# A change to a kernel

A Trainium2 kernel in raw Bass for eight cores. Each change is traced through the code before it is run; then its result is given, and at the end why.

## The inputs

From the reference program:

~~~python
kernel_name = 'mk_cond_resid_d1_seqx_r2_7c2c72'
_drawn_inputs = setup_inputs
def setup_inputs(seed: int=0):
    np.random.seed(seed)
    _w = jnp.asarray
    def _rec_inputs():
        import jax
        import jax.numpy as jnp
        _rk = jax.random.key(seed)
        x = 7.22e-05 + 1 * jax.random.normal(jax.random.fold_in(_rk, 1), (32, 512, 512), jnp.float32)
        _lenS = 512 - jax.random.randint(jax.random.fold_in(_rk, 7), (32,), 0, max(1, 512 // 4) + 1, jnp.int32)
        _lenS2 = 512 - jax.random.randint(jax.random.fold_in(_rk, 8), (32,), 0, max(1, 512 // 4) + 1, jnp.int32)
        cond_512 = 0.0061147 + 1.02565 * jax.random.normal(jax.random.fold_in(_rk, 11), (32, 256), jnp.float32)
        return (x, cond_512)
    x, cond_512 = _rec_inputs()
    def _L0_cond_setup():
        import jax, jax.numpy as jnp
        import numpy as np
        import math
        HEAD_NUM = 16
        EPS = 1e-08
        def modulated_linear(x, s, aff_w, aff_b, w, b):
            style = s @ aff_w.T + aff_b
            w_mod = w[None, :, :] * style[:, None, :]
            demod = jax.lax.rsqrt(jnp.sum(w_mod * w_mod, axis=2) + EPS)
            w_mod = w_mod * demod[:, :, None]
            return jnp.einsum('bni,boi->bno', x, w_mod) + b
        key = jax.random.key(seed)
        ks = jax.random.split(key, 6)
        B, N, F, S = (8, 512, 512, 256)
        return {'x': jax.random.normal(ks[0], (B, N, F), dtype=jnp.float32), 's': jax.random.normal(ks[1], (B, S), dtype=jnp.float32), 'k_aff_w': jax.random.normal(ks[2], (F, S), dtype=jnp.float32) * 0.02, 'k_aff_b': jnp.ones((F,), dtype=jnp.float32), 'k_w': jax.random.normal(ks[3], (F, F), dtype=jnp.float32) * 0.02, 'k_b': jnp.zeros((F,), dtype=jnp.float32), 'o_aff_w': jax.random.normal(ks[4], (F, S), dtype=jnp.float32) * 0.02, 'o_aff_b': jnp.ones((F,), dtype=jnp.float32), 'o_w': jax.random.normal(ks[5], (F, F), dtype=jnp.float32) * 0.02, 'o_b': jnp.zeros((F,), dtype=jnp.float32)}
    _L0_cond_all = _L0_cond_setup()
    _L0_cond_in = {k: v for k, v in _L0_cond_all.items() if k in ('k_aff_w', 'k_aff_b', 'k_w', 'k_b', 'o_aff_w', 'o_aff_b', 'o_w', 'o_b')}
    del _L0_cond_all
    return {'x': x, 'cond_512': cond_512, 'L0_cond_k_aff_w': _L0_cond_in['k_aff_w'], 'L0_cond_k_aff_b': _L0_cond_in['k_aff_b'], 'L0_cond_k_w': _L0_cond_in['k_w'], 'L0_cond_k_b': _L0_cond_in['k_b'], 'L0_cond_o_aff_w': _L0_cond_in['o_aff_w'], 'L0_cond_o_aff_b': _L0_cond_in['o_aff_b'], 'L0_cond_o_w': _L0_cond_in['o_w'], 'L0_cond_o_b': _L0_cond_in['o_b']}
def setup_inputs(seed=0):
    import zlib
    import numpy as np
    out = dict(_drawn_inputs(seed))
    spreads = {'L0_cond_k_aff_b': (1.0, 0.2),
     'L0_cond_k_b': (0.0, 0.1),
     'L0_cond_o_aff_b': (1.0, 0.2),
     'L0_cond_o_b': (0.0, 0.1)}
    factors = {}
    for name, (base, spread) in spreads.items():
        noise = np.random.default_rng([zlib.crc32(name.encode()), seed]).standard_normal(out[name].shape)
        drawn = base * np.exp(spread * noise) if base else spread * noise
        out[name] = jnp.asarray(drawn.astype(out[name].dtype))
    for name, factor in factors.items():
        out[name] = (out[name] * factor).astype(out[name].dtype)
    return out
~~~

## The kernel

This version passes the check below. Parts that the changes do not touch are left out, as marked.

~~~python
from contextlib import ExitStack
import concourse.bass as bass
from concourse import mybir
from concourse.alu_op_type import AluOpType as ALU
F32 = mybir.dt.float32
F32R = mybir.dt.float32r
ACT = mybir.ActivationFunctionType
AX_X = mybir.AxisListType.X
P = 128
CORES = 8
B = 32 // CORES
N, F, S = 512, 512, 256
H, D = 16, 32
C = F // P
SC = S // P
HC = H // C
G = N // P
Q = 4
QT = P // Q
PAIRS = QT // 2
OCT = QT // 8
BLK = 2 * H
NQ = B * Q
SCALE = float(D) ** -0.5
EPS = 1e-8
DMA = 16
AFF_BK, AFF_BO, BIAS_O = (C * n for n in range(3))
BIAS_K = 3 * C
COND = BIAS_K + H
PAIR_MASK = COND + SC * 32
PART = PAIR_MASK + 2
IDENT = PART + B
CONSTS = IDENT + P
HALF = P // 2
ITEMS = [("k", b, c, None) for b in range(B) for c in range(C)]
ITEMS += [("o", b, c, None) for b in range(B - 1) for c in range(C)]
ITEMS += [("o", B - 1, c, half) for half in range(2) for c in range(C)]
FIRST_O = B * C
LAST_O = FIRST_O + (B - 1) * C
ROUNDS = NQ // 2
FILLS = [[5, 6, 7], [8, 9], [10, 11], [12, 13], [14, 15, 16], [17, 18, 19], [20, 21, 22], [23, 24, 25]]
AFTER = FILLS[-1][-1] + 1
SPLITS = {3: 0, 5: 1}
def in_other_bank(p):
    return 2 <= p < C or p >= AFTER and (p - AFTER) % 4 >= 2
def in_front(p):
    return max((o for o in range(p) if (in_other_bank(o), o % 2) == (in_other_bank(p), p % 2)), default=None)
def place_of(c, hh):
    return C * hh + c
def build(nc, x, consts_in, turn_in, k_aff_t, k_w_t, o_aff_t, o_w_t, out):
# ... lines 51 to 53 left out
    with ExitStack() as ctx:
        def sb(name, shape, dtype=F32):
            return ctx.enter_context(nc.sbuf_tensor(name, shape, dtype))
        consts = sb("consts", [P, CONSTS])
# ... lines 58 to 65 left out
        demod_k = sb("demod_k", [P, H, B])
# ... lines 67 to 69 left out
        small = sb("small", [P, 1])
        xs = sb("xs", [P, B, C, N])
        split = sb("split", [P, 2, 2, C, N], F32R)
        kt = sb("kt", [P, 2, P, H])
        kd = sb("kd", [P, G, 2 * PAIRS, BLK])
        vs = sb("vs", [P, Q * OCT, P])
        ex = sb("ex", [P, 2, 512])
# ... lines 77 to 90 left out
        oc_last = oc[:, :, :, :].rearrange("p g c t -> p (g c t)").rearrange("p (s g c t) -> p s g c t", s=2, g=G, c=C)
        ident = consts[:, IDENT:IDENT + P]
        cond = consts[:, COND:COND + SC * 32].rearrange("p (k b) -> p k b", k=SC)
        part = consts[:, PART:PART + B]
        pair_mask = consts[:, PAIR_MASK:PAIR_MASK + 2]
        names = """
            consts_loaded turn_loaded aff_o_loaded wo_loaded zeroed
            style_k_ps style_o_ps var_k_ps turned_k_ps var_o_ps wk_squared wo_squared wo_hi wo_lo
            padded parts_ps parts_out factors_k factors_o root_k root_o split_hi split_lo proj_ps
            wk_act wk_pool half_ps kt_act kt_dve kd_dve kd_act kd_landed s_ps v_ps
            max_ready shifted exp_ready sum_ready inv_ready inv_masked
            prob_ready turned pt_act pt_dve pt_pool vs_ready av_ps ot_ready x_biased o_out stored""".split()
        s = {name: ctx.enter_context(nc.semaphore(name)) for name in names}
        def sems(name, count):
            return [ctx.enter_context(nc.semaphore(f"{name}{n}")) for n in range(count)]
        aff_k_loaded = sems("aff_k_loaded", 2)
        wk_loaded = sems("wk_loaded", C)
        x0_loaded = sems("x0_loaded", C)
        x_loaded = sems("x_loaded", B)
        oc_landed = sems("oc_landed", B + 1)
        oc_pool = sems("oc_pool", B + 1)
        def bank_pair(name):
            return ctx.enter_context(nc.psum_tensor(name, [P, 2, 512], F32))
        ps_p = bank_pair("ps_p")
        ps_s = bank_pair("ps_s")
        ps_v = bank_pair("ps_v")
        ps_a = bank_pair("ps_a")
        REGROUP = [(hh, g) for g in range(G) for hh in range(HC)]
        OF_POOL = [hg for n, hg in enumerate(REGROUP) if n in (3, 6, 9, 11, 13, 15)]
        OF_SP = [hg for hg in REGROUP if hg not in OF_POOL]
        def by_group(tile):
            return tile.rearrange("p (g t) -> p g t", g=G)
        def half_of(tile, half):
            return by_group(tile)[:, :, HALF * half:HALF * half + HALF]
        def kd_dma(eng, r, g):
            rows, slot, k = slice(32 * g, 32 * g + 32), 2 * r // Q % 2, 2 * r % Q
            return eng.dma_start(kd[rows, g, :, :].rearrange("p n f -> p (n f)"),
                                 kt[rows, slot, QT * k:QT * k + 2 * QT, :].rearrange("p t h -> p (t h)"))
        def oc_dma(eng, b, hh, g):
            return eng.dma_start(oc[32 * hh:32 * hh + 32, g, :, :], ot[32 * g:32 * g + 32, b % 2, HC * hh:HC * hh + HC, :])
        def oc_last_dma(eng, half, hh, g):
            return eng.dma_start(oc_last[32 * hh:32 * hh + 32, half, g, :, :],
                                 ot_last[32 * g:32 * g + 32, half, HC * hh:HC * hh + HC, :])
        def operand(b, i, half):
            return oc[:, :, i, :] if half is None else oc_last[:, half, :, i, :]
        def bank_of(p):
            return (ps_a if in_other_bank(p) else ps_p)[:, p % 2, :]
        def late_bank(p):
            return (ps_v if p < 2 else ps_s)[:, p % 2, :]
        block = ctx.enter_context(nc.Block())
        @block.sync
        def _(sp):
            def load():
                affine = k_aff_t.rearrange("(k p) i -> p k i", p=P)
                sp.dma_start(aff_k[:, :, 0:F // 2], affine[:, :, 0:F // 2]).then_inc(aff_k_loaded[0], DMA)
                sp.dma_start(consts[:, :], consts_in).then_inc(s["consts_loaded"], DMA)
                for c in range(2):
                    sp.dma_start(wk[:, c, :], wk_v[c]).then_inc(wk_loaded[c], DMA)
                    sp.dma_start(xs[:, 0, c, :], x_v[0, c]).then_inc(x0_loaded[c], DMA)
                sp.dma_start(aff_k[:, :, F // 2:F], affine[:, :, F // 2:F]).then_inc(aff_k_loaded[1], DMA)
                for c in range(2, C):
                    sp.dma_start(wk[:, c, :], wk_v[c]).then_inc(wk_loaded[c], DMA)
                for c in range(2, C):
                    sp.dma_start(xs[:, 0, c, :], x_v[0, c]).then_inc(x0_loaded[c], DMA)
                sp.dma_start(to_group[:, :, :], turn_in).then_inc(s["turn_loaded"], DMA)
                sp.wait_ge(s["half_ps"], 2)
                sp.dma_start(xs[:, 1, :, :], x_v[1].rearrange("c p n -> p c n")).then_inc(x_loaded[1], DMA)
                sp.wait_ge(s["proj_ps"], 1)
                sp.dma_start(wo_t[:, :, :], o_w_t.rearrange("(c p) o -> p c o", p=P)).then_inc(s["wo_loaded"], DMA)
                sp.dma_start(aff_o[:, :, :], o_aff_t.rearrange("(k p) i -> p k i", p=P)).then_inc(s["aff_o_loaded"], DMA)
            def load_x(b):
                sp.dma_start(xs[:, b, :, :], x_v[b].rearrange("c p n -> p c n")).then_inc(x_loaded[b], DMA)
            def diagonal(r):
                sp.wait_ge(s["kt_act"], C * (2 * r // Q) + C)
                if r == 1:
                    sp.wait_ge(s["kt_dve"], C)
                sp.wait_ge(s["s_ps"], 2 * r)
                for g in range(G):
                    kd_dma(sp, r, g).then_inc(s["kd_landed"], DMA)
            def regroup_out(b):
                sp.wait_ge(s["ot_ready"], Q * b + Q)
                if b == 0:
                    sp.wait_ge(s["wo_lo"], C)
                    sp.wait_ge(s["wo_squared"], C)
                else:
                    sp.wait_ge(s["split_lo"], C * b)
                for hh, g in OF_SP:
                    oc_dma(sp, b, hh, g).then_inc(oc_landed[b], DMA)
            def regroup_last(half):
                sp.wait_ge(s["ot_ready"], NQ - 2 + 2 * half)
                if half == 0:
                    sp.wait_ge(s["split_lo"], C * (B - 1))
                for hh, g in OF_SP:
                    oc_last_dma(sp, half, hh, g).then_inc(oc_landed[B - 1 + half], DMA)
            def store(b, c):
                done = C * b + c + 1 if b < B - 1 else C * B + c + 1
                sp.wait_ge(s["o_out"], done)
                sp.dma_start(out_v[b, c], xs[:, b, c, :]).then_inc(s["stored"], DMA)
            load()
            sp.wait_ge(s["s_ps"], 1)
            load_x(2)
            diagonal(1)
# ... lines 193 to 208 left out
            store(1, C - 1)
            regroup_last(1)
            for b in range(2, B):
                for c in range(C):
                    store(b, c)
            sp.wait_ge(s["stored"], B * C * DMA)
        @block.tensor
        def _(pe):
            def warm_up(bank, count):
                pe.wait_ge(s["padded"], 1)
                zeros = ex[:, 0, 0:2 * P]
                for _ in range(count):
                    nc.tensor.matmul(bank[:, 0:2 * P], zeros[:, 0:P], zeros, start=True, stop=True)
            def style_k(bank, half):
                if half == 0:
                    pe.wait_ge(s["consts_loaded"], DMA)
                pe.wait_ge(aff_k_loaded[half], DMA)
                for c in range(2 * half, 2 * half + 2):
                    for k in range(SC):
                        last = nc.tensor.matmul(bank[:, B * c:B * c + B], aff_k[:, k, P * c:P * c + P],
                                                cond[:, k, 0:B], start=(k == 0), stop=(k == SC - 1))
                last.then_inc(s["style_k_ps"], 1)
            def style_o(bank):
                pe.wait_ge(s["aff_o_loaded"], DMA)
                for c in range(C):
                    for k in range(SC):
                        last = nc.tensor.matmul(bank[:, B * c:B * c + B], aff_o[:, k, P * c:P * c + P],
                                                cond[:, k, 0:B], start=(k == 0), stop=(k == SC - 1))
                last.then_inc(s["style_o_ps"], 1)
            def partial_rows(bank, chunks, columns, rows):
                for k in range(chunks):
                    last = nc.tensor.matmul(bank[32 * k:32 * k + 32, :], columns[:, k, :], rows[:, k, :],
                                            start=True, stop=True)
                last.then_inc(s["parts_ps"], 1)
            def sum_parts(n, chunks, rows, bank, done):
                pe.wait_ge(s["parts_out"], n)
                used = slice(0, 32 * chunks)
                for c in range(C):
                    last = nc.tensor.matmul(bank[:, B * c:B * c + B], rows[used, P * c:P * c + P], part[used, :],
                                            start=True, stop=True)
                last.then_inc(s[done], 1)
            def turn_variance(bank):
                pe.wait_ge(s["turn_loaded"], DMA)
                pe.wait_ge(s["factors_k"], 5)
                for hh in range(HC):
                    last = nc.tensor.matmul(bank[:, C * B * hh:C * B * hh + C * B], to_group[:, hh, :],
                                            var_k[:, :, :].rearrange("p c b -> p (c b)"), start=True, stop=True)
                last.then_inc(s["turned_k_ps"], 1)
            def bank_free(p):
                o = in_front(p)
                if p in (AFTER + 2, AFTER + 3):
                    pe.wait_ge(s["ot_ready"], NQ - 2 + p % 2 + 1)
                elif o < FIRST_O:
                    pe.wait_ge(s["kt_act"], o + 1)
                else:
                    pe.wait_ge(s["o_out"], o - FIRST_O + 1)
            def keys(p):
                _, b, c, _ = ITEMS[p]
                bank = bank_of(p)
                bank_free(p)
                if c == 0:
                    pe.wait_ge(s["wk_pool"], C * b)
                    pe.wait_ge(x_loaded[b], DMA)
                for hh in range(HC):
                    for i in range(C):
                        for g in range(G):
                            last = nc.tensor.matmul(bank[32 * g:32 * g + 32, P * hh:P * hh + P],
                                                    wk_of[:, b % 2, i, P * c + D * hh:P * c + D * hh + D],
                                                    xs[:, b, i, P * g:P * g + P], start=(i == 0), stop=(i == C - 1))
                last.then_inc(s["proj_ps"], 1)
            def first_keys(p, half):
                bank = bank_of(p) if half == 0 else late_bank(p)
                for hh in range(HC):
                    for i in range(2 * half, 2 * half + 2):
                        if p == 0 and hh == 0:
                            pe.wait_ge(s["wk_act"], i + 1)
                            pe.wait_ge(x0_loaded[i], DMA)
                        for g in range(G):
                            last = nc.tensor.matmul(bank[32 * g:32 * g + 32, P * hh:P * hh + P],
                                                    wk_of[:, 0, i, P * p + D * hh:P * p + D * hh + D],
                                                    xs[:, 0, i, P * g:P * g + P], start=(i % 2 == 0), stop=(i % 2 == 1))
                last.then_inc(s["half_ps" if half == 0 else "proj_ps"], 1)
            def outputs(p):
                _, b, c, half = ITEMS[p]
                bank = bank_of(p)
                if half is not None:
                    bank = bank[:, 0:G * HALF]
                operands = C * b + (C if half else 0)
                bank_free(p)
                for i in range(C):
                    if c == 0:
                        pe.wait_ge(s["split_lo"], operands + i + 1)
                        if b == 0:
                            pe.wait_ge(s["wo_lo"], i + 1)
                    for a, d in ((0, 0), (0, 1), (1, 0)):
                        moving = split[:, b % 2, d, i, :]
                        if half is not None:
                            moving = half_of(moving, half)
                        last = nc.tensor.matmul(bank, wo[:, a, i, P * c:P * c + P], moving,
                                                start=(i == 0 and a == d), stop=(i == C - 1 and a == 1))
                last.then_inc(s["proj_ps"], 1)
            def projection(p):
                if p < FIRST_O:
                    keys(p)
                else:
                    outputs(p)
            def scores(q):
                b, k = divmod(q, Q)
                if q < 2:
                    pe.wait_ge(s[("kd_dve", "kd_act")[q]], 1)
                else:
                    pe.wait_ge(s["kd_landed"], q // 2 * G * DMA)
                if q >= 2:
                    pe.wait_ge(s["shifted"], q - 1)
                for u in range(OCT):
                    for pair in range(4):
                        tok = QT * k + 8 * u + 2 * pair
                        last = nc.tensor.matmul(
                            ps_s[32 * pair:32 * pair + 32, q % 2, P * u:P * u + P],
                            kt[:, b % 2, tok:tok + 2, :].rearrange("p t h -> p (t h)"),
                            kd[:, :, PAIRS * (q % 2) + 4 * u + pair, :], start=True, stop=True)
                last.then_inc(s["s_ps"], 1)
            def values(q):
                b, k = divmod(q, Q)
                if q >= 2:
                    pe.wait_ge(s["vs_ready"], q - 1)
                for u in range(OCT):
                    tok = QT * k + 8 * u
                    last = nc.tensor.transpose(ps_v[:, q % 2, P * u:P * u + P],
                                               kt[:, b % 2, tok:tok + 8, :].rearrange("p t h -> p (t h)"), ident)
                last.then_inc(s["v_ps"], 1)
            def attention(q):
                k = q % Q
# ... lines 342 to 348 left out
                    pe.wait_ge(s["factors_o"], 3)
                for u in range(OCT):
                    for g in range(G):
                        last = nc.tensor.matmul(ps_a[32 * g:32 * g + 32, q % 2, P * u:P * u + P],
                                                vs[:, OCT * k + u, 32 * g:32 * g + 32], pt[:, q % 2, g, u, :],
                                                start=True, stop=True)
                last.then_inc(s["av_ps"], 1)
            warm_up(ps_s[:, 1, :], 7)
            style_k(ps_v[:, 0, :], 0)
            warm_up(ps_s[:, 1, :], 16)
            first_keys(0, 0)
            style_k(ps_v[:, 0, :], 1)
            first_keys(1, 0)
            pe.wait_ge(s["factors_k"], 4)
            pe.wait_ge(s["wk_squared"], C)
            partial_rows(ps_v[:, 1, :], C, style_sq[:, 0, :, :], wk_sq)
            first_keys(2, 0)
            sum_parts(1, C, ex[:, 0, :], ps_s[:, 0, :], "var_k_ps")
            first_keys(3, 0)
            turn_variance(ps_s[:, 1, :])
            first_keys(0, 1)
            first_keys(1, 1)
            first_keys(2, 1)
            pe.wait_ge(s["factors_k"], 9)
            first_keys(3, 1)
            keys(C)
            for r in range(ROUNDS):
                scores(2 * r)
                scores(2 * r + 1)
                values(2 * r)
                values(2 * r + 1)
                if r == 0:
                    style_o(ps_a[:, 0, :])
                    projection(FILLS[0][0])
# ... lines 383 to 399 left out
        def _(act):
            def wo_high(i):
                nc.scalar.activation(wo[:, 0, i, :], wo_t[:, i, :], ACT.Copy).then_inc(s["wo_hi"], 1)
            def scale_wk(i):
                act.wait_ge(wk_loaded[i], DMA)
                act.wait_ge(s["factors_k"], 1 + i // 2 * 2)
                nc.scalar.activation(wk_of[:, 0, i, :], wk[:, i, :], ACT.Copy,
                                     scale=style[:, 0, i, 0:1]).then_inc(s["wk_act"], 1)
            def split_high(b, i, half=None):
                dst = split[:, b % 2, 0, i, :]
                dst = by_group(dst) if half is None else half_of(dst, half)
                nc.scalar.activation(dst, operand(b, i, half), ACT.Copy,
                                     scale=style[:, 1, i, b:b + 1]).then_inc(s["split_hi"], 1)
            def slot_free(b):
                if b >= 2:
                    act.wait_ge(s["proj_ps"], FIRST_O + C * (b - 1))
            def split_out(b, i):
                if i == 0:
                    slot_free(b)
                    act.wait_ge(oc_landed[b], len(OF_SP) * DMA)
                    act.wait_ge(oc_pool[b], len(OF_POOL) * DMA)
                split_high(b, i)
            def split_last_out(half):
                b = B - 1
                if half == 0:
                    slot_free(b)
                act.wait_ge(oc_landed[b + half], len(OF_SP) * DMA)
                act.wait_ge(oc_pool[b + half], len(OF_POOL) * DMA)
                for i in range(C):
                    split_high(b, i, half)
            def keys_out(p):
                _, b, c, _ = ITEMS[p]
                if b == 0:
                    act.wait_ge(s["half_ps"], p + 1)
                else:
                    act.wait_ge(s["proj_ps"], p + 1)
                if b >= 2:
                    act.wait_ge(s["v_ps"], Q * (b - 1))
                for hh in range(HC):
                    n = place_of(c, hh)
                    last = nc.scalar.activation(kt[:, b % 2, :, n], bank_of(p)[:, P * hh:P * hh + P], ACT.Identity,
                                                bias=consts[:, BIAS_K + n:BIAS_K + n + 1],
                                                scale=demod_k[:, n, b:b + 1])
                last.then_inc(s["kt_act"], 1)
            def first_diagonal(q):
                act.wait_ge(s["zeroed"], 1)
                act.wait_ge(s["kt_dve"], C)
                for g in range(G):
                    rows = slice(32 * g, 32 * g + 32)
                    last = nc.scalar.activation(
                        kd[rows, g, PAIRS * q:PAIRS * q + PAIRS, :],
                        kt[rows, 0, QT * q:QT * q + QT, :].rearrange("p t h -> p (t h)").rearrange(
                            "p (n f) -> p n f", n=PAIRS), ACT.Copy)
                last.then_inc(s["kd_act"], 1)
            def load_sqrt():
                act.wait_ge(s["padded"], 1)
                nc.scalar.activation(small[:, :], ex[:, 0, 0:1], ACT.Sqrt)
            def load_exp():
                nc.scalar.activation(small[:, :], consts[:, BIAS_O:BIAS_O + 1], ACT.Exp)
            def parts_out(n, bank, rows):
                act.wait_ge(s["parts_ps"], n)
                nc.scalar.activation(rows, bank, ACT.Copy).then_inc(s["parts_out"], 1)
            def exps(q):
                act.wait_ge(s["shifted"], q + 1)
                nc.scalar.activation(ex[:, q % 2, :], ex[:, q % 2, :], ACT.Exp, scale=SCALE).then_inc(s["exp_ready"], 1)
            def spread(q):
                act.wait_ge(s["turned"], q + 1)
                if q == 0:
                    act.wait_ge(s["zeroed"], 2)
                if q >= 2:
                    act.wait_ge(s["av_ps"], q - 1)
                for pair in range(2):
                    rows = slice(32 * pair, 32 * pair + 32)
                    last = nc.scalar.activation(
                        pt[rows, q % 2, :, :, 32 * pair:32 * pair + 32].rearrange("p g u f -> p u g f"),
                        turned[rows, q % 2, :].rearrange("p (u g f) -> p u g f", u=OCT, g=G), ACT.Copy)
                last.then_inc(s["pt_act"], 1)
            def values_out(q):
                k = q % Q
                act.wait_ge(s["v_ps"], q + 1)
                if q >= Q:
                    act.wait_ge(s["av_ps"], q - Q + 1)
                nc.scalar.activation(vs[:, OCT * k:OCT * k + OCT, :],
                                     ps_v[:, q % 2, :].rearrange("p (u f) -> p u f", u=OCT),
                                     ACT.Copy).then_inc(s["vs_ready"], 1)
            def attention_out(q):
                b, k = divmod(q, Q)
                act.wait_ge(s["av_ps"], q + 1)
                if k == 0 and b >= 2:
                    act.wait_ge(oc_landed[b - 2], len(OF_SP) * DMA)
                    act.wait_ge(oc_pool[b - 2], len(OF_POOL) * DMA)
                if b < B - 1:
                    dst = ot[:, b % 2, :, QT * k:QT * k + QT]
# ... lines 493 to 497 left out
            load_sqrt()
            act.wait_ge(s["consts_loaded"], DMA)
            for i in range(C):
                scale_wk(i)
            parts_out(1, ps_v[:, 1, :], ex[:, 0, :])
            act.wait_ge(s["turned_k_ps"], 1)
            nc.scalar.activation(root_of_k[:, :, :].rearrange("p h b -> p (h b)"), ps_s[:, 1, 0:H * B],
                                 ACT.Sqrt).then_inc(s["root_k"], 1)
            load_exp()
            act.wait_ge(s["factors_k"], 9)
            for p in range(C):
                keys_out(p)
            first_diagonal(1)
            keys_out(C)
            for r in range(ROUNDS):
                q0, q1 = 2 * r, 2 * r + 1
                exps(q0)
                exps(q1)
                values_out(q0)
                values_out(q1)
# ... lines 518 to 529 left out
                if r == 1:
                    act.wait_ge(s["factors_o"], 3)
                    nc.scalar.activation(root_of_o[:, :, :], var_o[:, :, :], ACT.Sqrt).then_inc(s["root_o"], 1)
                    load_exp()
                if r in SPLITS:
# ... lines 535 to 539 left out
                if r == 0:
                    act.wait_ge(s["wo_loaded"], DMA)
                    for i in range(C):
                        wo_high(i)
# ... lines 544 to 548 left out
        def _(dve):
            def wo_low(i):
                dve.wait_ge(s["wo_hi"], i + 1)
                nc.vector.tensor_tensor(wo[:, 1, i, :], wo_t[:, i, :], wo[:, 0, i, :].bitcast(F32),
                                        ALU.subtract).then_inc(s["wo_lo"], 1)
            def split_low(b, i, half=None):
                high, low = split[:, b % 2, 0, i, :], split[:, b % 2, 1, i, :]
                high, low = (by_group(t) if half is None else half_of(t, half) for t in (high, low))
                dve.wait_ge(s["split_hi"], C * b + (C if half else 0) + i + 1)
                nc.vector.scalar_tensor_tensor(out=low, in0=operand(b, i, half), scalar=style[:, 1, i, b:b + 1],
                                               in1=high.bitcast(F32),
                                               op0=ALU.mult, op1=ALU.subtract).then_inc(s["split_lo"], 1)
            def styles(m, bank, chunks, done, n):
                bias = consts[:, (AFF_BK, AFF_BO)[m]:(AFF_BK, AFF_BO)[m] + C]
                cols = slice(B * chunks.start, B * chunks.stop)
                nc.vector.tensor_tensor(style[:, m, chunks, :], bank[:, cols].rearrange("p (c b) -> p c b", b=B),
                                        bias[:, chunks].unsqueeze(2).to_broadcast([P, chunks.stop - chunks.start, B]),
                                        ALU.add).then_inc(s[done], 1)
                dve.wait_ge(s[done], n)
                nc.vector.tensor_tensor(style_sq[:, m, chunks, 0:B], style[:, m, chunks, :], style[:, m, chunks, :],
                                        ALU.mult).then_inc(s[done], 1)
            def add_eps(var, bank, ready, done):
                dve.wait_ge(s[ready], 1)
                nc.vector.tensor_scalar(var, bank[:, 0:C * B].rearrange("p (c b) -> p c b", c=C),
                                        EPS, None, ALU.add).then_inc(s[done], 1)
            def inverse_root(var, tmp, res, root, done, n):
                dve.wait_ge(s[root], 1)
                nc.vector.reciprocal(res, tmp).then_inc(s[done], 1)
                dve.wait_ge(s[done], n + 1)
                nc.vector.tensor_tensor(tmp, res, res, ALU.mult).then_inc(s[done], 1)
                dve.wait_ge(s[done], n + 2)
                nc.vector.scalar_tensor_tensor(out=tmp, in0=tmp, scalar=-0.5, in1=var,
                                               op0=ALU.mult, op1=ALU.mult).then_inc(s[done], 1)
                dve.wait_ge(s[done], n + 3)
                nc.vector.scalar_tensor_tensor(out=res, in0=tmp, scalar=1.5, in1=res,
                                               op0=ALU.add, op1=ALU.mult).then_inc(s[done], 1)
            def first_keys_out(p):
                _, b, c, _ = ITEMS[p]
                dve.wait_ge(s["proj_ps"], p + 1)
                dve.wait_ge(s["kt_act"], p + 1)
                for hh in range(HC):
                    n = place_of(c, hh)
                    last = nc.vector.scalar_tensor_tensor(out=kt[:, 0, :, n], in0=late_bank(p)[:, P * hh:P * hh + P],
                                                          scalar=demod_k[:, n, b:b + 1], in1=kt[:, 0, :, n],
                                                          op0=ALU.mult, op1=ALU.add)
                last.then_inc(s["kt_dve"], 1)
            def first_diagonal(q):
                dve.wait_ge(s["zeroed"], 1)
                dve.wait_ge(s["kt_dve"], C)
                for g in range(G):
                    rows = slice(32 * g, 32 * g + 32)
                    last = nc.vector.tensor_copy(
                        kd[rows, g, PAIRS * q:PAIRS * q + PAIRS, :],
                        kt[rows, 0, QT * q:QT * q + QT, :].rearrange("p t h -> p (t h)").rearrange(
                            "p (n f) -> p n f", n=PAIRS))
                last.then_inc(s["kd_dve"], 1)
            def by_token(tile):
                return tile.rearrange("p (n j) -> p n j", j=H)
            def across(columns):
                return columns.unsqueeze(2).to_broadcast([P, 32, H])
            def maxima(q):
                r = q % 2
                dve.wait_ge(s["s_ps"], q + 1)
                nc.vector.tensor_reduce(mx[:, r, :], by_token(ps_s[:, r, :]), AX_X, ALU.max).then_inc(s["max_ready"], 1)
            def shift(q):
                r = q % 2
                if q >= 2:
                    dve.wait_ge(s["prob_ready"], q - 1)
                dve.wait_ge(s["max_ready"], q + 1)
                nc.vector.tensor_tensor(by_token(ex[:, r, :]), by_token(ps_s[:, r, :]), across(mx[:, r, :]),
                                        ALU.subtract).then_inc(s["shifted"], 1)
            def sums(q):
                r = q % 2
                dve.wait_ge(s["exp_ready"], q + 1)
                nc.vector.tensor_reduce(mx[:, r, :], by_token(ex[:, r, :]), AX_X, ALU.add).then_inc(s["sum_ready"], 1)
            def inverses(q):
                r = q % 2
                dve.wait_ge(s["sum_ready"], q + 1)
                nc.vector.reciprocal(inv[:, r, :], mx[:, r, :]).then_inc(s["inv_ready"], 1)
            def mask_inverses(q):
                pairs = inv[:, q % 2, :].rearrange("p (n t) -> p n t", t=2)
                dve.wait_ge(s["inv_ready"], q + 1)
                nc.vector.tensor_tensor(pairs, pairs, pair_mask.unsqueeze(1).to_broadcast([P, 16, 2]),
                                        ALU.mult).then_inc(s["inv_masked"], 1)
            def turn(q):
                r = q % 2
                dve.wait_ge(s["prob_ready"], q + 1)
                if q >= 2:
                    dve.wait_ge(s["pt_act"], q - 1)
                    dve.wait_ge(s["pt_pool"], q - 1)
                nc.vector.transpose(turned[:, r, :], prob[:, r, :]).then_inc(s["turned"], 1)
            def spread(q):
                dve.wait_ge(s["turned"], q + 1)
                if q == 0:
                    dve.wait_ge(s["zeroed"], 2)
                if q >= 2:
                    dve.wait_ge(s["av_ps"], q - 1)
                rows = slice(32 * 2, 32 * 2 + 32)
                nc.vector.tensor_copy(
                    pt[rows, q % 2, :, :, 32 * 2:32 * 2 + 32].rearrange("p g u f -> p u g f"),
                    turned[rows, q % 2, :].rearrange("p (u g f) -> p u g f", u=OCT, g=G)).then_inc(s["pt_dve"], 1)
            def finish(p):
                _, b, c, half = ITEMS[p]
                rows = xs[:, b, c, :]
                bank = bank_of(p)
                if half is not None:
                    rows, bank = half_of(rows, half), by_group(bank[:, 0:G * HALF])
                dve.wait_ge(s["proj_ps"], p + 1)
                dve.wait_ge(s["x_biased"], C * b + c + 1)
                nc.vector.scalar_tensor_tensor(out=rows, in0=bank, scalar=demod_o[:, c, b:b + 1], in1=rows,
                                               op0=ALU.mult, op1=ALU.add).then_inc(s["o_out"], 1)
            nc.vector.memset(ex[:, 0, 0:2 * P], 0.0).then_inc(s["padded"], 1)
            nc.vector.memset(style_sq[:, :, :, :], 0.0).then_inc(s["padded"], 1)
            dve.wait_ge(s["padded"], 2)
            dve.wait_ge(s["consts_loaded"], DMA)
            for half in range(2):
                dve.wait_ge(s["style_k_ps"], half + 1)
                styles(0, ps_v[:, 0, :], slice(2 * half, 2 * half + 2), "factors_k", 2 * half + 1)
            add_eps(var_k[:, :, :], ps_s[:, 0, :], "var_k_ps", "factors_k")
            inverse_root(ps_s[:, 1, 0:H * B].rearrange("p (h b) -> p h b", h=H), root_of_k[:, :, :], demod_k[:, :, :],
                         "root_k", "factors_k", 5)
            dve.wait_ge(s["factors_k"], 9)
            for p in range(C):
                first_keys_out(p)
            first_diagonal(0)
            for r in range(ROUNDS):
                q0, q1 = 2 * r, 2 * r + 1
                maxima(q0)
                shift(q0)
                maxima(q1)
                shift(q1)
                if r == 0:
# ... lines 681 to 722 left out
        def _(pool):
            def scale_wk(b, i):
                rows = style[:, 0, i, b:b + 1].to_broadcast([P, F])
                nc.gpsimd.tensor_tensor(wk_of[:, b % 2, i, :], wk[:, i, :], rows, ALU.mult).then_inc(s["wk_pool"], 1)
            def square(w_t, w_sq, i, done):
                nc.gpsimd.tensor_tensor(w_sq[:, i, :], w_t[:, i, :], w_t[:, i, :], ALU.mult).then_inc(s[done], 1)
            def normalize(q):
                r = q % 2
                pool.wait_ge(s["inv_masked"], q + 1)
                if q >= 2:
                    pool.wait_ge(s["turned"], q - 1)
                nc.gpsimd.tensor_tensor(prob[:, r, :].rearrange("p (n j) -> p n j", j=H),
                                        ex[:, r, :].rearrange("p (n j) -> p n j", j=H),
                                        inv[:, r, :].unsqueeze(2).to_broadcast([P, 32, H]),
                                        ALU.mult).then_inc(s["prob_ready"], 1)
            def spread(q):
                pool.wait_ge(s["prob_ready"], q // 2 * 2 + 2)
                pool.wait_ge(s["turned"], q + 1)
                if q >= 2:
                    pool.wait_ge(s["av_ps"], q - 1)
                rows = slice(32 * 3, 32 * 3 + 32)
                nc.gpsimd.tensor_copy(
                    pt[rows, q % 2, :, :, 32 * 3:32 * 3 + 32].rearrange("p g u f -> p u g f"),
                    turned[rows, q % 2, :].rearrange("p (u g f) -> p u g f", u=OCT, g=G)).then_inc(s["pt_pool"], 1)
            def regroup_out(b):
                pool.wait_ge(s["ot_ready"], Q * b + Q)
                if b == 0:
                    pool.wait_ge(s["wo_lo"], C)
                else:
                    pool.wait_ge(s["split_lo"], C * b)
                for hh, g in OF_POOL:
                    oc_dma(pool, b, hh, g).then_inc(oc_pool[b], DMA)
            def regroup_last(half):
                pool.wait_ge(s["ot_ready"], NQ - 2 + 2 * half)
                if half == 0:
                    pool.wait_ge(s["split_lo"], C * (B - 1))
                for hh, g in OF_POOL:
                    oc_last_dma(pool, half, hh, g).then_inc(oc_pool[B - 1 + half], DMA)
            def add_bias(b, c):
                rows = xs[:, b, c, :]
                pool.wait_ge(s["pt_pool"], 2 * (C * b + c) // 4 * 2 + 2)
                pool.wait_ge(s["proj_ps"], C * b + C)
                nc.gpsimd.tensor_tensor(rows, rows, consts[:, BIAS_O + c:BIAS_O + c + 1].to_broadcast([P, N]),
                                        ALU.add).then_inc(s["x_biased"], 1)
            nc.gpsimd.memset(kd[:, :, :, :], 0.0).then_inc(s["zeroed"], 1)
            for i in range(C):
                pool.wait_ge(wk_loaded[i], DMA)
                square(wk, wk_sq, i, "wk_squared")
            pool.wait_ge(s["factors_k"], 3)
            for i in range(C):
                scale_wk(1, i)
# ... lines 774 to 777 left out
            for r in range(ROUNDS):
# ... lines 779 to 786 left out
                if r < 2:
                    pool.wait_ge(s["pt_pool"], 2 * r + 2)
                    pool.wait_ge(s["proj_ps"], C * r + C)
                    for i in range(C):
                        scale_wk(r + 2, i)
# ... lines 792 to 796 left out
def kernel(x, cond_512, L0_cond_k_aff_w, L0_cond_k_aff_b, L0_cond_k_w, L0_cond_k_b,
# ... lines 798 to 801 left out
    def columns(v):
        return np.asarray(v).reshape(-1, P).T
# ... lines 804 to 808 left out
    bias_k = np.tile(np.asarray(L0_cond_k_b).reshape(C, HC, D).transpose(2, 1, 0).reshape(D, H), (G, 1))
# ... lines 810 to 818 left out
    for core in range(CORES):
# ... lines 820 to 822 left out
        consts = np.concatenate([columns(L0_cond_k_aff_b), columns(L0_cond_o_aff_b), columns(L0_cond_o_b),
                                 bias_k, cond_t.reshape(P, -1), pair_mask, part, np.eye(P, dtype=np.float32)], axis=1)
# ... lines 825 to 827 left out
    args = [nc.dram_tensor(f"in_{name}", a.shape, F32, kind="ExternalInput").ap() for name, a in per_core[0].items()]
    out = nc.dram_tensor("out", (B, F, N), F32, kind="ExternalOutput").ap()
# ... lines 830 to 834 left out
~~~

## The check

Each version is built for the chip and then run in the instruction-level simulator with its race detector on. The run must end, and the outputs must be finite and agree with the reference within bounds. A version can fail by a data race, a semaphore race, a deadlock, NaN or inf, wrong values, a read of memory that it has not written, or a refusal by the build. The simulator fills memory that was never written with NaN and refuses most reads of bytes that still belong to an earlier tile.

## Change 1, to the kernel above

~~~diff
--- before.py
+++ after.py
@@ -97,7 +97,7 @@
             consts_loaded turn_loaded aff_o_loaded wo_loaded zeroed
             style_k_ps style_o_ps var_k_ps turned_k_ps var_o_ps wk_squared wo_squared wo_hi wo_lo
             padded parts_ps parts_out factors_k factors_o root_k root_o split_hi split_lo proj_ps
-            wk_act wk_pool half_ps kt_act kt_dve kd_dve kd_act kd_landed s_ps v_ps
+            wk_act wk_pool kt_act kt_dve kd_dve kd_act kd_landed s_ps v_ps
             max_ready shifted exp_ready sum_ready inv_ready inv_masked
             prob_ready turned pt_act pt_dve pt_pool vs_ready av_ps ot_ready x_biased o_out stored""".split()
         s = {name: ctx.enter_context(nc.semaphore(name)) for name in names}
@@ -135,8 +135,6 @@
             return oc[:, :, i, :] if half is None else oc_last[:, half, :, i, :]
         def bank_of(p):
             return (ps_a if in_other_bank(p) else ps_p)[:, p % 2, :]
-        def late_bank(p):
-            return (ps_v if p < 2 else ps_s)[:, p % 2, :]
         block = ctx.enter_context(nc.Block())
         @block.sync
         def _(sp):
@@ -153,9 +151,9 @@
                 for c in range(2, C):
                     sp.dma_start(xs[:, 0, c, :], x_v[0, c]).then_inc(x0_loaded[c], DMA)
                 sp.dma_start(to_group[:, :, :], turn_in).then_inc(s["turn_loaded"], DMA)
-                sp.wait_ge(s["half_ps"], 2)
+                sp.wait_ge(s["proj_ps"], 1)
                 sp.dma_start(xs[:, 1, :, :], x_v[1].rearrange("c p n -> p c n")).then_inc(x_loaded[1], DMA)
-                sp.wait_ge(s["proj_ps"], 1)
+                sp.wait_ge(s["proj_ps"], 2)
                 sp.dma_start(wo_t[:, :, :], o_w_t.rearrange("(c p) o -> p c o", p=P)).then_inc(s["wo_loaded"], DMA)
                 sp.dma_start(aff_o[:, :, :], o_aff_t.rearrange("(k p) i -> p k i", p=P)).then_inc(s["aff_o_loaded"], DMA)
             def load_x(b):
@@ -215,7 +213,7 @@
         @block.tensor
         def _(pe):
             def warm_up(bank, count):
-                pe.wait_ge(s["padded"], 1)
+                pe.wait_ge(s["padded"], 2)
                 zeros = ex[:, 0, 0:2 * P]
                 for _ in range(count):
                     nc.tensor.matmul(bank[:, 0:2 * P], zeros[:, 0:P], zeros, start=True, stop=True)
@@ -260,6 +258,8 @@
                     pe.wait_ge(s["ot_ready"], NQ - 2 + p % 2 + 1)
                 elif o < FIRST_O:
                     pe.wait_ge(s["kt_act"], o + 1)
+                    if o < C:
+                        pe.wait_ge(s["kt_dve"], o + 1)
                 else:
                     pe.wait_ge(s["o_out"], o - FIRST_O + 1)
             def keys(p):
@@ -276,18 +276,18 @@
                                                     wk_of[:, b % 2, i, P * c + D * hh:P * c + D * hh + D],
                                                     xs[:, b, i, P * g:P * g + P], start=(i == 0), stop=(i == C - 1))
                 last.then_inc(s["proj_ps"], 1)
-            def first_keys(p, half):
-                bank = bank_of(p) if half == 0 else late_bank(p)
+            def first_keys(p):
+                bank = bank_of(p)
                 for hh in range(HC):
-                    for i in range(2 * half, 2 * half + 2):
+                    for i in range(C):
                         if p == 0 and hh == 0:
                             pe.wait_ge(s["wk_act"], i + 1)
                             pe.wait_ge(x0_loaded[i], DMA)
                         for g in range(G):
                             last = nc.tensor.matmul(bank[32 * g:32 * g + 32, P * hh:P * hh + P],
                                                     wk_of[:, 0, i, P * p + D * hh:P * p + D * hh + D],
-                                                    xs[:, 0, i, P * g:P * g + P], start=(i % 2 == 0), stop=(i % 2 == 1))
-                last.then_inc(s["half_ps" if half == 0 else "proj_ps"], 1)
+                                                    xs[:, 0, i, P * g:P * g + P], start=(i == 0), stop=(i == C - 1))
+                last.then_inc(s["proj_ps"], 1)
             def outputs(p):
                 _, b, c, half = ITEMS[p]
                 bank = bank_of(p)
@@ -355,22 +355,18 @@
                 last.then_inc(s["av_ps"], 1)
             warm_up(ps_s[:, 1, :], 7)
             style_k(ps_v[:, 0, :], 0)
-            warm_up(ps_s[:, 1, :], 16)
-            first_keys(0, 0)
+            warm_up(ps_s[:, 1, :], 20)
+            pe.wait_ge(s["factors_k"], 1)
             style_k(ps_v[:, 0, :], 1)
-            first_keys(1, 0)
             pe.wait_ge(s["factors_k"], 4)
             pe.wait_ge(s["wk_squared"], C)
             partial_rows(ps_v[:, 1, :], C, style_sq[:, 0, :, :], wk_sq)
-            first_keys(2, 0)
+            first_keys(0)
             sum_parts(1, C, ex[:, 0, :], ps_s[:, 0, :], "var_k_ps")
-            first_keys(3, 0)
+            first_keys(1)
             turn_variance(ps_s[:, 1, :])
-            first_keys(0, 1)
-            first_keys(1, 1)
-            first_keys(2, 1)
-            pe.wait_ge(s["factors_k"], 9)
-            first_keys(3, 1)
+            first_keys(2)
+            first_keys(3)
             keys(C)
             for r in range(ROUNDS):
                 scores(2 * r)
@@ -429,13 +425,10 @@
                     split_high(b, i, half)
             def keys_out(p):
                 _, b, c, _ = ITEMS[p]
-                if b == 0:
-                    act.wait_ge(s["half_ps"], p + 1)
-                else:
-                    act.wait_ge(s["proj_ps"], p + 1)
+                act.wait_ge(s["proj_ps"], p + 1)
                 if b >= 2:
                     act.wait_ge(s["v_ps"], Q * (b - 1))
-                for hh in range(HC):
+                for hh in range(HC // 2 if b == 0 else HC):
                     n = place_of(c, hh)
                     last = nc.scalar.activation(kt[:, b % 2, :, n], bank_of(p)[:, P * hh:P * hh + P], ACT.Identity,
                                                 bias=consts[:, BIAS_K + n:BIAS_K + n + 1],
@@ -443,6 +436,7 @@
                 last.then_inc(s["kt_act"], 1)
             def first_diagonal(q):
                 act.wait_ge(s["zeroed"], 1)
+                act.wait_ge(s["kt_act"], C)
                 act.wait_ge(s["kt_dve"], C)
                 for g in range(G):
                     rows = slice(32 * g, 32 * g + 32)
@@ -453,7 +447,7 @@
                 last.then_inc(s["kd_act"], 1)
             def load_sqrt():
                 act.wait_ge(s["padded"], 1)
-                nc.scalar.activation(small[:, :], ex[:, 0, 0:1], ACT.Sqrt)
+                nc.scalar.activation(small[:, :], small[:, :], ACT.Sqrt)
             def load_exp():
                 nc.scalar.activation(small[:, :], consts[:, BIAS_O:BIAS_O + 1], ACT.Exp)
             def parts_out(n, bank, rows):
@@ -585,15 +579,15 @@
             def first_keys_out(p):
                 _, b, c, _ = ITEMS[p]
                 dve.wait_ge(s["proj_ps"], p + 1)
-                dve.wait_ge(s["kt_act"], p + 1)
-                for hh in range(HC):
+                for hh in range(HC // 2, HC):
                     n = place_of(c, hh)
-                    last = nc.vector.scalar_tensor_tensor(out=kt[:, 0, :, n], in0=late_bank(p)[:, P * hh:P * hh + P],
-                                                          scalar=demod_k[:, n, b:b + 1], in1=kt[:, 0, :, n],
-                                                          op0=ALU.mult, op1=ALU.add)
+                    last = nc.vector.tensor_scalar(kt[:, 0, :, n], bank_of(p)[:, P * hh:P * hh + P],
+                                                   demod_k[:, n, b:b + 1], consts[:, BIAS_K + n:BIAS_K + n + 1],
+                                                   ALU.mult, ALU.add)
                 last.then_inc(s["kt_dve"], 1)
             def first_diagonal(q):
                 dve.wait_ge(s["zeroed"], 1)
+                dve.wait_ge(s["kt_act"], C)
                 dve.wait_ge(s["kt_dve"], C)
                 for g in range(G):
                     rows = slice(32 * g, 32 * g + 32)
@@ -657,9 +651,10 @@
                 dve.wait_ge(s["x_biased"], C * b + c + 1)
                 nc.vector.scalar_tensor_tensor(out=rows, in0=bank, scalar=demod_o[:, c, b:b + 1], in1=rows,
                                                op0=ALU.mult, op1=ALU.add).then_inc(s["o_out"], 1)
+            nc.vector.memset(small[:, :], 0.0).then_inc(s["padded"], 1)
             nc.vector.memset(ex[:, 0, 0:2 * P], 0.0).then_inc(s["padded"], 1)
             nc.vector.memset(style_sq[:, :, :, :], 0.0).then_inc(s["padded"], 1)
-            dve.wait_ge(s["padded"], 2)
+            dve.wait_ge(s["padded"], 3)
             dve.wait_ge(s["consts_loaded"], DMA)
             for half in range(2):
                 dve.wait_ge(s["style_k_ps"], half + 1)
~~~

### Trace

1. The hunks, in order.
 - Names: semaphore `half_ps` goes.
 - `late_bank` goes, so `ps_v` and `ps_s` no longer take key halves.
 - SP: the loads of `xs[:, 1]` and `wo_t` wait on `proj_ps` 1 and 2.
 - `warm_up`: `padded` 2 instead of 1.
 - `bank_free`: for `o < C`, also `kt_dve >= o + 1`.
 - `first_keys(p)`: all four chunks into `bank_of(p)`, one `proj_ps` increment.
 - PE start: reordered, `warm_up` 20, new `factors_k` 1 wait, `factors_k` 9 wait removed.
 - `keys_out`: waits `proj_ps`; for b=0 only hh 0 and 1.
 - ACT and DVE `first_diagonal`: also wait `kt_act` C.
 - `load_sqrt`: reads `small`.
 - `first_keys_out`: loses its `kt_act` wait; hh 2 and 3 from `bank_of(p)` by `tensor_scalar`.
 - DVE start: memset of `small`, `padded` counts to 3.

2. Semaphores. Is `half_ps` still used? The printed uses, in SP, `first_keys` and `keys_out`, are all replaced. Before, each of p=0..3 gave `proj_ps` once, in the late half; now once in the whole. Pool's `proj_ps, C * b + C` and ACT's `FIRST_O + C * (b - 1)` therefore keep their meaning. SP's waits of 1 and 2 come from `first_keys(0)` and `(1)`, both ahead of `keys(C)`, which needs `x_loaded[1]`. No cycle there.

3. `padded`. DVE increments it for `small`, then `ex`, then `style_sq`: 1, 2, 3. ACT's wait of 1 covers `small`, PE's wait of 2 covers `ex[:, 0, 0:2 * P]`, DVE's wait of 3 covers `style_sq`. VectorE's queue is strict FIFO, and the values are reached by one engine's increments. `small` is written before its new read. `load_exp` later overwrites `small` on ACT itself, and its value has no printed reader.

4. Start order on PE. Could it deadlock?
 - `style_k` half 0 gives `style_k_ps` 1; DVE's `styles` gives `factors_k` 1 and 2; PE passes its wait of 1 and issues half 1; DVE reaches 4.
 - The wait also keeps half 1's writes to bank `ps_v[:, 0]` behind DVE's read of half 0. Formerly `wk_act` 1 in `first_keys(0, 0)` gave this, since `scale_wk(0)` waits `factors_k` 1.
 - `partial_rows` then needs `wk_squared` 4 from Pool, which depends only on loads.
 - `first_keys(0)` needs `wk_act` 1..4; ACT needs `factors_k` 1 and 3, already reached. `parts_out` follows on ACT, then `sum_parts`, `factors_k` 5, `turn_variance`, `root_k`, `factors_k` 9.
 - The cycle is absent.

5. The removed `factors_k` 9 wait guarded a write of `late_bank(3)` = `ps_s[:, 1]`, which `inverse_root` reads as `var`. `first_keys(3)` now writes `ps_a[:, 1]`. The next write of `ps_s[:, 1]` is `scores(1)`, which waits on `kd_act`, hence on `kt_dve` C, issued after `factors_k` 9. Likewise `ps_v[:, 0]` is next written by `values(0)`, long after `styles`. Closed.

6. Accumulation. For p=0, each hh and quadrant g gets i=0 with start, i=1, 2, then i=3 with stop. The Trainium skill's PSUM page says `first_mm` clears bits of a bank × quadrant. Each hh finishes all four i before hh+1 starts, so no open group loses its bits.

7. Keys in `kt`. ACT writes n = c and 4+c, DVE writes n = 8+c and 12+c: all 16 heads for c=0..3, disjoint bytes. The `tensor_scalar` takes `demod_k` and `BIAS_K` columns, both fp32 `[P, 1]` in SBUF; one tensor input from PSUM is legal. The affine is bank * demod + bias, equal to ACT's. Both `first_diagonal` forms wait `kt_act` 4 and `kt_dve` 4; SP's `diagonal(1)` has both too. PE's `scores(0)` and `scores(1)` inherit these. Closed.

8. Reuse of the banks. p=4: `in_front(4)` = 0, so PE waits `kt_act` 1 and `kt_dve` 1 before writing `ps_p[:, 0]`. p=5: o=1, both at 2. `ps_a[:, 0]`, from p=2, is next written by `style_o`, behind `scores(0)`, whose `kd_dve` needs all four of each. PE against the readers is ordered.

9. The two readers against each other. Does anything keep ACT and DVE apart on one bank? ACT runs `act.wait_ge(s["factors_k"], 9)` then `keys_out(p)`, which waits `proj_ps` p+1. DVE runs `dve.wait_ge(s["factors_k"], 9)` then `first_keys_out(p)`, which waits `proj_ps` p+1 as well, and `dve.wait_ge(s["kt_act"], p + 1)` is deleted.
 - p=0: ACT reads `ps_p[:, 0, 0:256]` while DVE reads `ps_p[:, 0, 256:512]`, all 128 partitions, one 2 KiB bank.
 - p=2: `ps_a[:, 0]`; p=3: `ps_a[:, 1]`, the same split.
 Both are released by the same counts, so at p=0 they start almost together.

10. Do disjoint columns or read-only access excuse this? The Trainium skill's PSUM page says two engines on the same bank × quadrant at once collide, ScalarE read against VectorE read and disjoint columns included, with an error and wrong data for the readers. The old code kept ACT on `ps_p`/`ps_a` and DVE on `ps_v`/`ps_s` for these keys, so no bank was shared. Nothing printed orders the new pair, and `bank_free` only protects later PE writes.

11. Weighing. Semaphore counts, start order, initialisation, accumulation and `kt` coverage close. The shared-bank reads of step 9 stay open, first met at p=0 and released by common waits. The remaining doubt is whether the race detector counts read against read as a bank conflict; if not, the rest would pass. The forecast is a data race in the form of a PSUM bank conflict between ACT's `keys_out(0)` and DVE's `first_keys_out(0)`.

Verdict before the run: it fails with a data race (chance of passing: 40 in 100).

### Result

The version failed with a data race.

~~~text
PsumBankConflict: PSUM bank conflict (core 0): DVE READ(ps_p) and the earlier Activation READ(ps_p) both use PSUM bank 0, partitions 0-31, and nothing orders them: the earlier instruction is Activation instruction #9 and engine DVE is only synchronized with Activation instructions through #7.
Prior Instruction I-2347 : ACT Activation wait:S[proj_ps]>=1 out=[dt.float32@kt_set:[[4096, 128], [16, 128]]] in=[dt.float32@ps_p_set:[[1024, 128], [1, 128]], dt.float32@consts_set+12:[[226, 128], [1, 1]], dt.float32@demod_k_set:[[64, 128], [1, 1]], 0] func=ActivationFunctionType.Identity 
Current Instruction I-2677 : DVE TensorScalarPtr wait:S[proj_ps]>=1 out=[dt.float32@kt_set+8:[[4096, 128], [16, 128]]] in=[dt.float32@ps_p_set+256:[[1024, 128], [1, 128]], dt.float32@demod_k_set+32:[[64, 128], [1, 1]], dt.float32@consts_set+20:[[226, 128], [1, 1]]] op0=AluOpType.mult reverse0=False op1=AluOpType.add reverse1=False apply_transpose=False is_tensor_scalar_addr=False is_scalar_tensor_tensor=False is_tensor_tensor_scan=False negate_second_output=False 
~~~

## Trying a fix

Step 9 found this fault: DVE's `ps_p_set+256` read is `first_keys_out(0)`, hh=2; Activation #9 is the first read of `keys_out(0)`, beyond #7, the `root_k` activation. The deleted `kt_act` wait set it off; restoring it in the shared helper orders p=0 to 3.

~~~diff
--- before.py
+++ after.py
@@ -580,4 +580,5 @@
                 _, b, c, _ = ITEMS[p]
                 dve.wait_ge(s["proj_ps"], p + 1)
+                dve.wait_ge(s["kt_act"], p + 1)
                 for hh in range(HC // 2, HC):
                     n = place_of(c, hh)
~~~

`kt_act` p+1 comes from the last activation of `keys_out(p)`, so DVE enters each bank after ACT has left it, and ACT goes on to another bank. ACT waits for `kt_dve` only in `first_diagonal(1)`, after all four increments, so no cycle forms; `keys_out(C)` returns to bank 0 behind that wait. The remaining risk is an overlay in left-out lines that relied on the old `proj_ps` 1, which came after `turn_variance`. That weighs little. Chance of passing: 88 in 100.

The patched version passed the check.

The run confirms that the restored `kt_act` wait clears the conflict and that no second fault stops this check; the version was not run on a chip. It cures the fault. It gives up the two readers' overlap within a bank and the change's removal of that wait. `bank_free`'s `kt_act` wait for `o < C` is now implied by `kt_dve`. The overlay risk was a guess at left-out lines. Giving each bank one reader would be another place to mend.

## Why change 1 failed

The rule that decides is from the Trainium skill's PSUM page, and the message applies it: two engines on one bank × quadrant collide, ScalarE read against VectorE read and disjoint columns included. A chip would be harmed when the reads overlap in time: an error and wrong data for the readers.

In the first kernel DVE read `late_bank(p)`, in `ps_v` and `ps_s`, behind the `kt_act` wait.

The trace in hindsight. The forecast was right. Steps 9 and 10 decided it and hold. The result settles the doubt in step 11: the detector does count read against read. Step 9 lists p = 0, 2 and 3; p = 1 on `ps_p[:, 1]` has the same split. The trace named no second fault, and the patched version showed none. No deciding step rested on left-out lines, though step 3's "no printed reader" covers only printed code.

To carry over. When a change divides the evacuation of one matmul result between ScalarE and VectorE, check that each PSUM bank × quadrant goes to one engine or that a wait orders the two, since reads of disjoint columns still collide.
